# A change to a kernel

A Trainium2 kernel in raw Bass. Each change is traced through the code before it is run; then its result is given, and at the end why.

## The inputs

From the reference program:

~~~python
kernel_name = 'mk_pixart_seq_d4_seqx_r4_4a2764'
~~~

The reference program's inputs, by name, type and shape:

~~~text
x: float32 [2, 1024, 256]
cond_1024: float32 [2, 256]
ctx_1024: float32 [2, 77, 256]
mask_BxS2_bf1: bool [2, 77]
mask_SxS_bk0: bool [1024, 1024]
L0_xcond_adaLN_W: float32 [256, 2304]
L0_xcond_adaLN_b: float32 [2304]
L0_xcond_norm1_w: float32 [256]
L0_xcond_qkv_W: float32 [256, 768]
L0_xcond_attn_out_W: float32 [256, 256]
L0_xcond_normc_w: float32 [256]
L0_xcond_cq_W: float32 [256, 256]
L0_xcond_ck_W: float32 [256, 256]
L0_xcond_cv_W: float32 [256, 256]
L0_xcond_co_W: float32 [256, 256]
L0_xcond_norm2_w: float32 [256]
L0_xcond_mlp_W1: float32 [256, 1024]
L0_xcond_mlp_b1: float32 [1024]
L0_xcond_mlp_W2: float32 [1024, 256]
L0_xcond_mlp_b2: float32 [256]
L1_xcond_W_mod: float32 [256, 1536]
L1_xcond_b_mod: float32 [1536]
L1_xcond_W_qkv: float32 [256, 768]
L1_xcond_b_qkv: float32 [768]
L1_xcond_W_proj: float32 [256, 256]
L1_xcond_b_proj: float32 [256]
L1_xcond_W_qc: float32 [256, 256]
L1_xcond_b_qc: float32 [256]
L1_xcond_W_kvc: float32 [256, 512]
L1_xcond_b_kvc: float32 [512]
L1_xcond_W_cproj: float32 [256, 256]
L1_xcond_b_cproj: float32 [256]
L1_xcond_W_mlp1: float32 [256, 1024]
L1_xcond_b_mlp1: float32 [1024]
L1_xcond_W_mlp2: float32 [1024, 256]
L1_xcond_b_mlp2: float32 [256]
L2_xcond_w_ada: float32 [256, 2304]
L2_xcond_b_ada: float32 [2304]
L2_xcond_w_qkv: float32 [256, 768]
L2_xcond_b_qkv: float32 [768]
L2_xcond_w_so: float32 [256, 256]
L2_xcond_b_so: float32 [256]
L2_xcond_w_q: float32 [256, 256]
L2_xcond_b_q: float32 [256]
L2_xcond_w_kv: float32 [256, 512]
L2_xcond_b_kv: float32 [512]
L2_xcond_w_co: float32 [256, 256]
L2_xcond_b_co: float32 [256]
L2_xcond_w_m1: float32 [256, 2048]
L2_xcond_b_m1: float32 [2048]
L2_xcond_w_m2: float32 [1024, 256]
L2_xcond_b_m2: float32 [256]
L3_xcond_ln1_w: float32 [512, 256]
L3_xcond_ln1_b: float32 [512]
L3_xcond_ln2_w: float32 [512, 256]
L3_xcond_ln2_b: float32 [512]
L3_xcond_ln3_w: float32 [512, 256]
L3_xcond_ln3_b: float32 [512]
L3_xcond_qkv_w: float32 [768, 256]
L3_xcond_sa_out_w: float32 [256, 256]
L3_xcond_q_w: float32 [256, 256]
L3_xcond_k_w: float32 [256, 256]
L3_xcond_v_w: float32 [256, 256]
L3_xcond_ca_out_w: float32 [256, 256]
L3_xcond_ffn_w1: float32 [1024, 256]
L3_xcond_ffn_b1: float32 [1024]
L3_xcond_ffn_w2: float32 [256, 1024]
L3_xcond_ffn_b2: float32 [256]
~~~

## The kernel

This version passes the check below. Parts that the changes do not touch are left out, as marked.

~~~python
from contextlib import ExitStack
import numpy as np
import concourse.bass as bass
from concourse import mybir
BATCH, TOKENS, FEAT = 2, 1024, 256
HEADS, HEAD = 16, 16
CTX = 77
HIDDEN = 1024
TOPK = 16
WINDOW, SHIFT = 128, 64
P = 128
KF = FEAT // P
TILES = TOKENS // P
GROUP = 4
GROUPS = HEADS // GROUP
BLOCK = 512
BLOCKS = TOKENS // BLOCK
PARTS = 6 * HEAD
ROWS = PARTS + 3
PART_OF = {"q": (0, 0, 0, 1, 1, 2), "k": (0, 1, 2, 0, 1, 0)}
VCOLS = 2 * HEAD
A_SLOTS, B_SLOTS, RING = 2, 3, 3
LEAD = 10
NEG = -float(2.0 ** 100)
GONE = -3.0e38
LAYERS = [
    dict(name="L0", eps=1e-5, rope=512, cross_rope=0, mask=True, kind="full", silu_cond=False, act="tanh",
         mod=["adaLN_W"], gates=(2, 5, 8), norms=[(1, 0), (4, 3), (7, 6)]),
    dict(name="L1", eps=1e-6, rope=0, cross_rope=0, mask=False, kind="full", silu_cond=True, act="tanh",
         gates=(2, None, 5), norms=[(1, 0), None, (4, 3)]),
    dict(name="L2", eps=1e-6, rope=0, cross_rope=0, mask=False, kind="window", silu_cond=True, act="swiglu",
         gates=(2, 5, 8), norms=[(1, 0), (4, 3), (7, 6)]),
    dict(name="L3", eps=1e-5, rope=1024, cross_rope=1024, mask=False, kind="full", silu_cond=False, act="erf",
         gates=(None, None, None), norms=[(0, 1), (0, 1), (0, 1)]),
]
NORMS = [(l, i) for l, cfg in enumerate(LAYERS) for i in range(3) if cfg["norms"][i] is not None]
NCOLS = len(NORMS) * 2 * KF
class Step(dict):
    def __getattr__(self, name):
        return self[name]
    def __setattr__(self, name, value):
        self[name] = value
def plan():
    steps = []
    count = dict(m=0, a=1, b=0, c=0, split=0, pv=0, xn=0, xadd=0, group=0, q=0, k=0, od=0, gate=0,
                 ost=0, stats=0, topk=0, mid=0)
    all_groups = []
    turned_topk = []
# ... lines 49 to 52 left out
    def take(kind, n=1):
        count[kind] += n
        return count[kind] - n
    def add(kind, **kw):
        s = Step(kind=kind, **kw)
        steps.append(s)
        return s
    def norm_steps(l, i):
        last = []
        for b in range(BATCH):
            n = take("stats")
            add("stats", l=l, i=i, b=b, stats=n, xadd=count["xadd"])
            for blk in range(BLOCKS):
                s = add("norm", l=l, i=i, b=b, blk=blk, b0=take("b", KF), xn=take("xn"), stats=n)
                turned.append(s.b0 + KF)
                s.xn_b = turned[-3] if len(turned) > 2 else 0
            last.append(s.b0 + KF - 1)
        return last
    def project(l, which, b, hh, blk, ht, rope, whiches_cross):
        s = add("project", l=l, which=which, b=b, hh=hh, blk=blk, ht=ht, bn=take("b"), rope=rope,
                split=take("split"), width=BLOCK, cross=whiches_cross,
                before=projected[which] // BLOCKS)
        projected[which] += 1
        return s
    def rotate(s):
        if s.rope:
            s.an = take("a")
            add("rotate", of=s)
        add("split", of=s)
        if s.blk == BLOCKS - 1:
            buf = s.which
            take(buf)
            add("scratch", of=s)
    def attention(l, cross, ht):
        cfg = LAYERS[l]
        kind = "topk" if cross and cfg["kind"] == "window" else "cross" if cross else cfg["kind"]
        whiches = ("q",) if cross else ("q", "k")
        first, second = [], []
        groups = []
        for n in range(BATCH * GROUPS):
            g = Step(l=l, cross=cross, akind=kind, b=n // GROUPS, g=n % GROUPS, local=n, n=take("group"))
            g.m = take("m") if kind != "topk" else None
# ... lines 95 to 97 left out
        def projection_items(b, hh):
            return [("project", b, hh, w, blk) for w in whiches for blk in range(BLOCKS)]
        spread = {"full": {0: [(0, 1)], 1: [(1, 0)], 2: [(1, 1)]},
                  "window": {0: [(0, 1)], 1: [(1, 0)], 2: [(1, 1)]},
                  "cross": {0: [(0, 1), (1, 0)], 1: [(1, 1)]},
                  "topk": {0: [(0, 1)], 1: [(1, 0), (1, 1)]}}[kind]
        first += projection_items(0, 0) + [("flush",)]
        for g in groups:
            first.append(("load", g))
            units = {"full": GROUP * TILES, "window": GROUP, "cross": TILES // 2, "topk": 0}[kind]
# ... lines 108 to 116 left out
            if kind != "topk":
# ... lines 118 to 126 left out
        pos = 0
        emitted = {}
        unsplit = []
        def do_first():
            nonlocal pos
            item = first[pos]
            pos += 1
            if item[0] == "project":
                _, b, hh, which, blk = item
                s = project(l, which, b, hh, blk, ht[b], cfg["cross_rope" if cross else "rope"], cross)
                if unsplit:
                    rotate(unsplit.pop())
                unsplit.append(s)
                return 0
            if item[0] == "flush":
                rotate(unsplit.pop())
                return 0
            if item[0] == "load":
                g = item[1]
                g.written = {w: count[w] for w in whiches}
                g.before = all_groups[g.n - RING] if g.n >= RING else None
                filled[g.slot] += len(whiches)
                g.filled = filled[g.slot]
                add("load", g=g)
                return 0
            if item[0] == "first":
                _, g, u = item
                add("first", g=g, u=u, an=take("a"))
                g.last_a = count["a"] - 1
                return 1
            g = item[1]
            g.max_b = take("b")
            maxima[g.slot] += 1
            g.max_filled = maxima[g.slot]
            add("max", g=g, m=g.m)
            emitted[g.n] = True
            return 0
        def run_first(units, until=None):
            nonlocal pos
            done = 0
            while pos < len(first):
                if until is not None:
                    if until in emitted:
                        return
                elif done >= units:
                    if first[pos][0] not in ("max", "project", "flush"):
                        return
                done += do_first()
        per_group = {"full": GROUP * TILES, "window": GROUP, "cross": TILES // 2, "topk": 0}[kind]
        total_steps = BLOCKS * (TILES if kind == "full" else 1)
        per_step = per_group // total_steps if per_group else 0
        lead = LEAD if kind == "full" else per_group
        if kind == "topk":
            while pos < len(first) and not (first[pos][0] == "load" and first[pos][1].local >= 2):
                do_first()
        else:
            run_first(0, until=groups[0].n)
            run_first(lead)
# ... lines 185 to 187 left out
        def tick():
            for item in list(late):
                item[0] -= 1
                if item[0] <= 0:
                    late.remove(item)
                    item[1]()
        def emit_pv():
            nonlocal pending
            if pending is None:
                return
            s = pending
            pending = None
            take("pv")
            if s.kt == 0:
                s.g.cn = take("c")
            s.cn = s.g.cn
            add("pv", of=s)
            if s.last:
                s.ost = take("ost")
                add("out_stage", of=s)
        def turn_topk():
            nonlocal pending
            if not unturned:
                return
            k = unturned.pop()
            k.bn = take("b", 2)
            k.ep_b = turned_topk[-1] if turned_topk else 0
            turned_topk.append(k.bn + 2)
            add("topk_turn", of=k)
            if k.t == TILES // BLOCKS // 2 - 1:
                k.of.last_b = count["b"] - 1
                pending = k.of
                emit_pv()
        unturned = []
        def out_of(g):
            s = add("dense", l=l, b=g.b, hh=g.g // 2, n=take("od"), ost=g.ost_last, akind=kind)
            late.append([1, lambda: add("reciprocal", of=s)])
            late.append([3 if kind == "full" else 2, lambda: add("normalise", of=s)])
            if g.g == GROUPS - 1:
                def out():
                    for u in range(TILES // 2):
                        add("out", l=l, cross=cross, b=g.b, u=u, an=take("a"), od=count["od"], xadd=take("xadd"),
                            gate=gates_seen)
                late.append([6 if kind == "full" else 3, out])
        for item in second:
            if item[0] == "v":
                g = item[1]
                emit_pv()
# ... lines 236 to 239 left out
            elif item[0] == "second":
                _, g, qh, kt, last = item
                if kind == "topk":
                    while pos < len(first) and not (first[pos][0] == "load" and first[pos][1].local > g.local + 1):
# ... lines 244 to 247 left out
                if kind == "topk":
                    for t in range(TILES // BLOCKS // 2):
                        k = add("topk", of=s, g=g, qh=qh, t=t, an=take("a"), n=take("topk"))
# ... lines 251 to 260 left out
                if kind != "topk":
                    pending = s
                tick()
            else:
                g = item[1]
                if kind == "topk":
                    turn_topk()
                emit_pv()
                g.ost_last = count["ost"] - 1
                g.pv_last = count["pv"] - 1
                if g.g % 2 == 1:
                    out_of(g)
# ... lines 273 to 275 left out
    for l, cfg in enumerate(LAYERS):
# ... lines 277 to 307 left out
        def down(h):
            for u in range(BLOCK // P // 2):
                add("down", l=l, b=h.b, blk=h.blk, u=u, an=take("a"), xadd=take("xadd"), par=h.par,
                    hid_b=h.hid_b, hid_a=h.hid_a, gate=gates_seen)
            if l == len(LAYERS) - 1:
                add("store", b=h.b, blk=h.blk, xadd=count["xadd"])
# ... lines 314 to 324 left out
def blocks_kernel(nc, ins, out):
    f32, bf16, u8 = mybir.dt.float32, mybir.dt.bfloat16, mybir.dt.uint8
    ALU, ACT, AX = mybir.AluOpType, mybir.ActivationFunctionType, mybir.AxisListType
    steps, total = plan()
    ctx = ExitStack()
    with ctx:
        def sb(name, shape, dt=f32):
            return ctx.enter_context(nc.sbuf_tensor(name, shape, dt))
        def sem(name):
            return ctx.enter_context(nc.semaphore(name))
        X = sb("x_tok", [P, BATCH * TILES, FEAT])
        HT = sb("h_feat", [P, KF, BATCH, TOKENS])
        RINGS = sb("rings", [P, 2, RING * GROUP * TOKENS // 2])
        Q6 = RINGS[:, 0, :].bitcast(bf16).rearrange("p (s h t) -> p s h t", s=RING, h=GROUP)
        K6 = RINGS[:, 1, :].bitcast(bf16).rearrange("p (s h t) -> p s h t", s=RING, h=GROUP)
        KC = RINGS[:, 1, :].bitcast(bf16).rearrange("p (s t) -> p s t", s=RING)[:, :, 0:HEADS * 80]\
            .rearrange("p s (h t) -> p s h t", t=80)
        WORK = sb("work", [P, 5120])
        RAW = WORK[:, 0:1024].rearrange("p (s t) -> p s t", s=2)
        ROT = WORK[:, 1024:1536]
        CTN = WORK[:, 1536:1536 + KF * BATCH * CTX].rearrange("p (k t) -> p k t", k=KF)
        SPLIT = {w: WORK[:, o:o + 1536].bitcast(bf16).rearrange("p (j t) -> p j t", j=3)
                 for w, o in (("q", 2048), ("k", 3584))}
        HID = [RINGS[:, 0, 0:4096].rearrange("p (j t) -> p j t", j=HIDDEN // P),
               WORK[:, 0:4096].rearrange("p (j t) -> p j t", j=HIDDEN // P)]
        VA = sb("v_and_ones", [P, TILES, HEADS, VCOLS])
        PT = sb("probs", [P, 2, GROUP, BLOCK])
        XN = PT[:, 0, :, :].rearrange("p (s c) t -> p s (c t)", s=2).rearrange("p s (c t) -> p s c t", t=FEAT)
        OST = sb("out_stage", [P, 2, BLOCK])
        DEN = sb("denominators", [P, TOKENS])
        GW = DEN[:, 0:KF * FEAT].rearrange("p (k f) -> p k f", k=KF)
        WR = sb("w_mlp", [P, 8192])
        MASKT = WR[:, 0:4096].bitcast(bf16).rearrange("p (t q) -> p t q", t=TILES)
        MASKQ = WR[:, 4096:8192].bitcast(bf16).rearrange("p (t q) -> p t q", t=TILES)
        W2 = WR[:, 4096:6144].rearrange("p (k f) -> p k f", k=HIDDEN // P)
        ROPE_L3 = WR[:, 6144:8192].rearrange("p (c t) -> p c t", c=2)
        NSC = 2 * GROUP * CTX
        TS = WR[:, 6144:6144 + 2 * NSC].rearrange("p (s i k) -> p s i k", s=2, k=CTX)
        EP = WR[:, 6144 + 2 * NSC:6144 + 3 * NSC].rearrange("p (i k) -> p i k", k=CTX)
        S3 = RINGS[:, 1, 4096:4096 + 2 * NSC].rearrange("p (s i k) -> p s i k", s=2, k=CTX)
        WQKV = sb("w_qkv", [P, KF, 3 * FEAT])
        WO = sb("w_out", [P, KF, FEAT])
        WCQ = sb("w_cross_q", [P, KF, FEAT])
        WCKV = sb("w_cross_kv", [P, KF, 2 * FEAT])
        MISC = sb("rope0_or_context", [P, 1024])
        ROPE_L0 = MISC[:, :].rearrange("p (c t) -> p c t", c=2)
        CTOK = MISC[0:CTX, 0:512].rearrange("p (b f) -> p b f", b=BATCH)
        CNRM = MISC[0:CTX, 512:1024].rearrange("p (b f) -> p b f", b=BATCH)
        GB = sb("gates", [P, BATCH, 2, FEAT])
        TMP = sb("branch_out", [P, 2, FEAT])
        BB = sb("row_biases", [P, 3, FEAT])
        CTXT = sb("ctx_feat", [P, KF, BATCH * CTX])
        IDF = sb("ident_f", [P, P])
        IDB = sb("ident_b", [P, P], bf16)
        ROTM = sb("rot_matrix", [P, P])
        COND = sb("cond", [P, 2, KF, BATCH])
        MODC = sb("mod_cols", [P, NCOLS, BATCH])
        MODB = sb("mod_bias_and_weight", [P, 2, NCOLS])
        COLS = sb("bias_cols", [P, 4, 24])
        STAT = sb("bn_stats", [P, TILES, 6])
        MV = sb("mean_var", [P, BATCH, TILES, 2])
        RSTD = sb("rstd", [P, BATCH, TILES])
        NM = sb("row_max", [P, 2, GROUP * TILES])
        NT = sb("neg_max", [GROUP * TILES, 2, P])
        MS = sb("neg_max_parts", [GROUP * TILES, 2, 3, P], bf16)
        JUNK = sb("masked_scores", [P, TOKENS], bf16)
        M8 = WORK[:, 1848:1976].rearrange("p (s i k) -> p s i k", s=2, k=8)
        M8B = WORK[:, 1976:2040].rearrange("p (i k) -> p i k", k=8)
        MROW = WORK[0:1, 1848:1848 + CTX].bitcast(bf16).rearrange("p (b t) -> p b t", b=BATCH)
        MCOL = sb("kv_mask_col", [CTX, BATCH])
        ONE = WORK[0:1, 1928:1928 + P // 2].bitcast(bf16)
        PA = ctx.enter_context(nc.psum_tensor("ring_a", [P, A_SLOTS, 1024], f32))
        PB = ctx.enter_context(nc.psum_tensor("ring_b", [P, B_SLOTS, BLOCK], f32))
        PC = ctx.enter_context(nc.psum_tensor("ring_c", [P, BLOCK], f32))
        QK_SCR = {w: nc.dram_tensor(f"scr_{w}", [BATCH, HEADS, 6, HEAD, TOKENS], bf16, kind="Internal").ap()
                  for w in "qk"}
        KC_SCR = nc.dram_tensor("scr_ctx_k", [HEADS, 6, HEAD, BATCH * CTX], bf16, kind="Internal").ap()
        MX_SCR = nc.dram_tensor("scr_max", [2, 3, GROUP * TILES, P], bf16, kind="Internal").ap()
        R_SCR = nc.dram_tensor("scr_recip", [2, 8, TOKENS], f32, kind="Internal").ap()
        O_SCR = nc.dram_tensor("scr_out", [BATCH, HEADS, VCOLS, TOKENS], f32, kind="Internal").ap()
        a_full, a_evac = sem("ring_a_filled"), sem("ring_a_evacuated")
        b_full, b_evac = sem("ring_b_filled"), sem("ring_b_evacuated")
        c_evac = sem("ring_c_evacuated")
# ... lines 408 to 410 left out
        k_ones, mask_ready = sem("k_ones_ready"), sem("mask_bias_ready")
# ... lines 412 to 422 left out
        od_in, norm_done, x_add = sem("dense_out_in"), sem("out_normalised"), sem("residual_added")
        tk_sel, tk_arg, tk_exp = sem("top_k_marked"), sem("top_k_arguments"), sem("top_k_exps")
# ... lines 425 to 427 left out
        def bcast(ap, n):
            return ap.unsqueeze(1).broadcast_to([ap.shape[0], n, ap.shape[-1]])
        def w1_view(l):
            n = 2 * HIDDEN if LAYERS[l]["act"] == "swiglu" else HIDDEN
            return WR[:, 0:KF * n].rearrange("p (k f) -> p k f", k=KF)
        def mod_col(l, i, s, kf):
            return (NORMS.index((l, i)) * 2 + s) * KF + kf
        rope_of = {0: ROPE_L0, 3: ROPE_L3}
        def rope_cols(s, c):
            t = rope_of[s.l][:, c, :]
            if s.which == "ck":
                return bcast(t[:, 0:CTX], BATCH)
            at = (s.blk * BLOCK) % s.rope
            return t[:, at:at + BLOCK]
        def tok_view(ap, s):
            return ap[:, 0:s.width].rearrange("p (b t) -> p b t", b=BATCH) if s.which == "ck" else ap[:, 0:s.width]
        def keys_of(g):
            return CTX if g.cross else P
        block = ctx.enter_context(nc.Block())
        @block.sync
        def _(sp):
            def weight(name, dst, src):
                sp.dma_start(dst, src).then_inc(w_in[name], 16)
            def kp(w):
                return w.rearrange("(k p) f -> p k f", p=P)
            def row(v):
                return v.rearrange("(o f) -> o f", o=1).broadcast_to([P, v.shape[0]])
# ... lines 455 to 461 left out
            MODW = RINGS[:, :, :].rearrange("p a t -> p (a t)")[:, 0:KF * NCOLS // KF * FEAT]\
# ... lines 463 to 573 left out
        def _(pe):
            def need_a(n):
                if n >= A_SLOTS:
                    pe.wait_ge(a_evac, n - A_SLOTS + 1)
                return PA[:, n % A_SLOTS, :]
            def need_b(n):
                if n >= B_SLOTS:
                    pe.wait_ge(b_evac, n - B_SLOTS + 1)
                return PB[:, n % B_SLOTS, :]
            mm = nc.tensor.matmul
            MODW = RINGS[:, :, :].rearrange("p a t -> p (a t)")[:, 0:KF * NCOLS // KF * FEAT]\
# ... lines 585 to 597 left out
            for s in steps:
# ... lines 599 to 665 left out
                elif s.kind in ("first", "topk"):
                    g = s.g
                    pe.wait_ge(ring_in[g.slot], 16 * g.filled)
                    if g.cross:
                        pe.wait_ge(kc_in, 32 * (g.l + 1))
# ... lines 671 to 676 left out
                    elif g.akind == "window":
                        for w in range(TILES):
                            last = mm(ps[:, w * P:(w + 1) * P], Q6[0:PARTS, g.slot, s.u, w * P:(w + 1) * P],
                                      K6[0:PARTS, g.slot, s.u, w * P:(w + 1) * P], start=True, stop=True)
                    else:
                        pair = s.u if s.kind == "first" else s.qh * 2 + s.t
# ... lines 683 to 694 left out
                elif s.kind == "max":
                    pe.wait_ge(a_evac, s.g.last_a + 1)
                    nc.tensor.transpose(need_b(s.g.max_b)[0:GROUP * TILES, 0:P], NM[:, s.m % 2, :], IDF[:])\
                        .then_inc(b_full, 1)
                elif s.kind == "scores":
                    s, h0, bn = s.of, s.h0, s.bn
                    g = s.g
                    pe.wait_ge(max_in[g.slot], 16 * g.max_filled)
                    pe.wait_ge(k_ones, 2 if g.l == 3 else 1)
                    if g.akind == "full" and LAYERS[g.l]["mask"]:
                        pe.wait_ge(mask_ready, 4)
                    q0 = s.qh * BLOCK
                    for h in (h0, h0 + 1):
                        ps = need_b(bn + h - h0)
                        if g.akind == "full":
                            masked = LAYERS[g.l]["mask"]
                            if masked:
                                mm(ps[:, :], IDB[:], MASKT[:, s.kt, q0:q0 + BLOCK], start=True, stop=False)
                            last = mm(ps[:, :], K6[0:ROWS, g.slot, h, s.kt * P:(s.kt + 1) * P],
                                      Q6[0:ROWS, g.slot, h, q0:q0 + BLOCK], start=not masked, stop=True)
                        elif g.akind == "window":
                            for i in range(BLOCK // WINDOW):
                                w = q0 + i * P
                                last = mm(ps[:, i * P:(i + 1) * P], K6[0:ROWS, g.slot, h, w:w + P],
                                          Q6[0:ROWS, g.slot, h, w:w + P], start=True, stop=True)
                        else:
                            last = mm(ps[0:CTX, :], KC[0:ROWS, g.b, g.g * GROUP + h, 0:CTX],
                                      Q6[0:ROWS, g.slot, h, q0:q0 + BLOCK], start=True, stop=True)
                        last.then_inc(b_full, 1)
                elif s.kind == "topk_turn":
                    k = s.of
                    pe.wait_ge(tk_exp, k.n + 1)
                    for t in range(2):
                        ps = need_b(k.bn + t)
                        for h in range(GROUP):
                            last = nc.tensor.transpose(ps[0:CTX, h * P:(h + 1) * P], EP[:, t * GROUP + h, :], IDF[:])
                        last.then_inc(b_full, 1)
                elif s.kind == "pv":
                    s = s.of
                    g, n = s.g, keys_of(s.g)
                    pe.wait_ge(b_evac, s.last_b + 1)
                    pe.wait_ge(a_evac, s.v_a + 1)
                    if s.kt == 0 and s.cn:
                        pe.wait_ge(c_evac, s.cn)
# ... lines 739 to 782 left out
        def _(act):
            def from_b(n):
                act.wait_ge(b_full, n + 1)
                return PB[:, n % B_SLOTS, :]
# ... lines 787 to 790 left out
            for s in steps:
# ... lines 792 to 827 left out
                elif s.kind == "max":
                    ps = from_b(s.g.max_b)
                    if s.m >= 2:
                        act.wait_ge(max_split, s.m - 1)
                    f(NT[:, s.m % 2, :], ps[0:GROUP * TILES, 0:P], ACT.Copy, scale=-1.0).then_inc(b_evac, 1)
                elif s.kind == "scores":
                    s, h0, bn = s.of, s.h0, s.bn
                    n = keys_of(s.g)
                    for h in (h0, h0 + 1):
                        ps = from_b(bn + h - h0)
                        if s.pv >= 2:
                            act.wait_ge(pv_done, s.pv - 1)
                        kw = dict(bias=MCOL[:, s.g.b:s.g.b + 1]) if s.g.cross and LAYERS[s.g.l]["mask"] else {}
                        f(PT[0:n, s.pv % 2, h, :], ps[0:n, :], ACT.Exp, **kw).then_inc(b_evac, 1)
                elif s.kind == "topk_turn":
                    k = s.of
                    act.wait_ge(tk_arg, k.n + 1)
                    f(EP, EP, ACT.Exp).then_inc(tk_exp, 1)
                    if k.of.pv >= 2:
                        act.wait_ge(pv_done, k.of.pv - 1)
                    for t in range(2):
                        ps = from_b(k.bn + t)
                        at = (k.t * 2 + t) * P
                        f(PT[0:CTX, k.of.pv % 2, :, at:at + P], ps[0:CTX, :].rearrange("p (h t) -> p h t", h=GROUP),
                          ACT.Copy).then_inc(b_evac, 1)
                elif s.kind == "out_stage":
                    s = s.of
                    act.wait_ge(pv_done, s.pv + 1)
                    if s.ost >= 2:
                        act.wait_ge(ost_out[s.ost % 2], 16 * (s.ost // 2))
                    f(OST[:, s.ost % 2, :], PC[:, :], ACT.Copy).then_inc(c_evac, 1)
                elif s.kind == "up":
                    ps = from_b(s.bn)
                    fn = {"tanh": ACT.Gelu_apprx_tanh, "erf": ACT.Gelu, "swiglu": ACT.Silu}[LAYERS[s.l]["act"]]
                    f(HID[s.par][:, s.j, :], ps, fn, bias=COLS[:, s.l, 8 + s.j:9 + s.j]).then_inc(b_evac, 1)
        @block.vector
        def _(dve):
            chain = [0]
            def link(ins_):
                chain[0] += 1
                ins_.then_inc(dve_step, 1)
                dve.wait_ge(dve_step, chain[0])
            def from_a(n):
                dve.wait_ge(a_full, n + 1)
                return PA[:, n % A_SLOTS, :]
            v = nc.vector
            def variance(var, eps):
                v.tensor_scalar(var, var, eps, None, ALU.add).then_inc(stats_ready, 1)
            def rstd(y, var, t, n):
                dve.wait_ge(rstd_ready, n + 1)
                link(v.reciprocal(y, y))
                link(v.tensor_tensor(t, y, y, ALU.mult))
                link(v.tensor_tensor(t, t, var, ALU.mult))
                link(v.tensor_scalar(t, t, -0.5, 1.5, ALU.mult, ALU.add))
                link(v.tensor_tensor(y, y, t, ALU.mult))
# ... lines 883 to 901 left out
            for s in steps:
# ... lines 903 to 967 left out
                elif s.kind in ("v", "ctx_v"):
# ... lines 969 to 975 left out
                    for t in range(nt):
                        bias = BB[0:n, 2, :].rearrange("p (h d) -> p h d", h=HEADS)
                        last = v.tensor_tensor(dst[:, t], src[:, t], bias, ALU.add)
                    last.then_inc(a_evac, 1)
                elif s.kind == "first":
                    g = s.g
                    ps = from_a(s.an)
                    if g.akind == "full" and LAYERS[g.l]["mask"]:
                        dve.wait_ge(mask_ready, 4)
                        h, t = s.u // TILES, s.u % TILES
                        dve.wait_ge(a_evac, s.an)
                        v.tensor_tensor_reduce(out=JUNK[:], in0=ps, in1=MASKQ[:, t, :], scale=1.0, scalar=-3.4e38,
                                               op0=ALU.add, op1=ALU.max, accum_out=NM[:, g.m % 2, s.u:s.u + 1])\
                            .then_inc(a_evac, 1)
                    elif g.akind == "full":
                        v.tensor_reduce(NM[:, g.m % 2, s.u:s.u + 1], ps, AX.X, ALU.max).then_inc(a_evac, 1)
                    elif g.akind == "window":
                        v.tensor_reduce(NM[:, g.m % 2, s.u * TILES:(s.u + 1) * TILES],
                                        ps.rearrange("p (w k) -> p w k", k=P), AX.X, ALU.max).then_inc(a_evac, 1)
                    else:
                        o = NM[:, g.m % 2, :].rearrange("p (h q) -> p q h", h=GROUP)
                        i_ = ps.rearrange("p (q h k) -> p q h k", q=2, k=P)
                        for t in range(2):
                            last = v.tensor_reduce(o[:, 2 * s.u + t, :], i_[:, t, 0:GROUP, 0:CTX], AX.X, ALU.max)
                        last.then_inc(a_evac, 1)
                elif s.kind == "topk":
                    p2 = s.n % 2
                    ps = from_a(s.an).rearrange("p (q h k) -> p q h k", q=2, k=P)
                    if s.n >= 2:
                        dve.wait_ge(tk_arg, s.n - 1)
                    for t in range(2):
                        last = v.tensor_copy(TS[:, p2, t * GROUP:(t + 1) * GROUP, :], ps[:, t, 0:GROUP, 0:CTX])
                    last.then_inc(a_evac, 1)
                    dve.wait_ge(a_evac, s.an + 1)
                    for i in range(8):
                        last = v.max(M8[:, p2, i, :], TS[:, p2, i, :])
# ... lines 1012 to 1018 left out
                    for i in range(8):
                        last = v.match_replace(S3[:, p2, i, :], M8B[:, i, :], S3[:, p2, i, :], GONE)
                    last.then_inc(tk_sel, 1)
                    dve.wait_ge(tk_sel, s.n + 1)
                elif s.kind == "reciprocal":
                    s = s.of
                    dve.wait_ge(den_in, 16 * (s.n + 1))
                    v.reciprocal(DEN[:, 0:TOKENS // HEAD], DEN[:, 0:TOKENS // HEAD]).then_inc(recip_done, 1)
                elif s.kind == "normalise":
                    s = s.of
                    dve.wait_ge(od_in, s.need)
                    v.tensor_tensor(HT[:, s.hh, s.b, :], HT[:, s.hh, s.b, :], DEN[:], ALU.mult).then_inc(norm_done, 1)
                elif s.kind in ("out", "down"):
# ... lines 1032 to 1046 left out
        def _(pool):
            chain = [0]
            def link(ins_):
                chain[0] += 1
                ins_.then_inc(pool_step, 1)
                pool.wait_ge(pool_step, chain[0])
# ... lines 1053 to 1055 left out
            for n, (dst, src) in enumerate(((MASKT, raw[:, 0:2048].bitcast(u8).rearrange("p (t q) -> p t q", t=TILES)),
# ... lines 1057 to 1059 left out
                (g_.tensor_scalar(dst, src, -1.0, -NEG, ALU.add, ALU.mult)
                 .then_inc(mask_ready, 1))
                pool.wait_ge(mask_ready, n + 1)
            pool.wait_ge(a_evac, 1)
            g_.memset(K6[PARTS:P, :, :, :], 1.0).then_inc(k_ones, 1)
            pool.wait_ge(k_ones, 1)
            for s in steps:
                if s.kind == "gate":
                    if s.l == 2 and s.i == 2:
                        g_.memset(K6[PARTS:P, 2, :, :], 1.0).then_inc(k_ones, 1)
                        pool.wait_ge(k_ones, 2)
                elif s.kind == "max":
                    p2 = s.m % 2
                    pool.wait_ge(b_evac, s.g.max_b + 1)
                    r, parts = NT[:, p2, :], MS[:, p2]
                    link(g_.tensor_copy(parts[:, 0, :], r))
                    link(g_.tensor_tensor(out=r, in0=r, in1=parts[:, 0, :], op=ALU.subtract))
                    link(g_.tensor_copy(parts[:, 1, :], r))
                    g_.tensor_tensor(out=parts[:, 2, :], in0=r, in1=parts[:, 1, :], op=ALU.subtract)\
                        .then_inc(max_split, 1)
                    pool.wait_ge(max_split, s.m + 1)
                    pool.dma_start(MX_SCR[p2].rearrange("j r t -> r j t"), MS[:, p2]).then_inc(mx_out, 16)
                    pool.wait_ge(mx_out, 16 * (s.m + 1))
                    pool.dma_start(Q6[PARTS:ROWS, s.g.slot].rearrange("p h t -> p (h t)"),
                                   MX_SCR[p2].rearrange("j r t -> j (r t)")).then_inc(max_in[s.g.slot], 16)
                elif s.kind == "topk":
                    p2 = s.n % 2
                    pool.wait_ge(tk_sel, s.n + 1)
                    link(g_.tensor_scalar(S3[:, p2], S3[:, p2], GONE * 0.9, -1.0e30, ALU.is_gt, ALU.mult))
                    if s.n:
                        pool.wait_ge(b_full, s.ep_b)
                    m = M8[:, p2, :, 0:1].broadcast_to([P, 8, CTX])
                    link(g_.tensor_tensor(out=EP, in0=TS[:, p2], in1=m, op=ALU.subtract))
                    g_.tensor_tensor(out=EP, in0=EP, in1=S3[:, p2], op=ALU.add).then_inc(tk_arg, 1)
                    pool.wait_ge(tk_arg, s.n + 1)
                elif s.kind in ("out", "down"):
                    i = 2 if s.kind == "down" else int(s.cross)
                    pool.wait_ge(a_evac, s.an + 1)
                    if LAYERS[s.l]["gates"][i] is not None:
                        pool.wait_ge(gate_ready, s.gate)
                        link(g_.tensor_tensor(out=TMP[:], in0=TMP[:], in1=bcast(GB[:, s.b, 1, :], 2), op=ALU.add))
                    t0 = s.b * TILES + (s.blk * 4 if s.kind == "down" else 0) + s.u * 2
                    g_.tensor_tensor(out=X[:, t0:t0 + 2, :], in0=X[:, t0:t0 + 2, :], in1=TMP[:], op=ALU.add)\
                        .then_inc(x_add, 1)
                    pool.wait_ge(x_add, s.xadd + 1)
def kernel(**inputs):
    import concourse.bacc as bacc
# ... lines 1107 to 1110 left out
    def cols(v):
        return v.reshape(-1, P).T
    def rope_table(n, repeat):
        inv = 1.0 / 10000.0 ** (np.arange(0, HEAD, 2, dtype=f32) / f32(HEAD))
        ang = np.outer(np.concatenate([inv, inv]), np.arange(n, dtype=f32)).astype(f32)
        sign = np.concatenate([-np.ones(HEAD // 2), np.ones(HEAD // 2)])[:, None]
        return np.stack([np.tile(np.cos(ang), (8, 1)), np.tile(np.sin(ang) * sign, (8, 1))], 1).astype(f32)
# ... lines 1118 to 1120 left out
    L = {l: (lambda n, l=l: a[f"L{l}_xcond_{n}"]) for l in range(4)}
# ... lines 1122 to 1180 left out
    for name, v in d.items():
        v = np.ascontiguousarray(v)
        arrays["in_" + name] = v
        aps[name] = nc.dram_tensor("in_" + name, v.shape, mybir.dt.from_np(v.dtype), kind="ExternalInput").ap()
    out = nc.dram_tensor("out_x", (BATCH, TOKENS, FEAT), mybir.dt.float32, kind="ExternalOutput").ap()
# ... lines 1186 to 1189 left out
~~~

## The check

Each version is built for the chip and then run in the instruction-level simulator with its race detector on. The run must end, and the outputs must be finite and agree with the reference within bounds. A version can fail by a data race, a semaphore race, a deadlock, NaN or inf, wrong values, a read of memory that it has not written, or a refusal by the build. The simulator fills memory that was never written with NaN and refuses most reads of bytes that still belong to an earlier tile. The race detector takes semaphore waits and drains, with what follows from them, as order. Queue order serves between TensorE's matmuls and transposes, except in the row-tile case below; on another engine it does not order a compute instruction's write after an earlier compute instruction's read, whatever the distance. It also counts as data races, when nothing orders them, two engines on one PSUM bank and 32-partition quadrant, reads included; two matmuls from different row tiles of one tiling mode into one bank and quadrant; and two Pool instructions in which different Q7 cores both read or both write the same 16 partitions, the cores being counted from each operand's start partition. A wait on an engine's compute instruction covers its earlier compute instructions. Most reads of SBUF or PSUM bytes last written under another tensor's name are refused, padding included.

## Change 1, to the kernel above

~~~diff
--- before.py
+++ after.py
@@ -43,7 +43,7 @@
 def plan():
     steps = []
     count = dict(m=0, a=1, b=0, c=0, split=0, pv=0, xn=0, xadd=0, group=0, q=0, k=0, od=0, gate=0,
-                 ost=0, stats=0, topk=0, mid=0)
+                 ost=0, stats=0, topk=0, mid=0, sel=0)
     all_groups = []
     turned_topk = []
     projected = dict(q=0, k=0)
@@ -85,26 +85,26 @@
             add("scratch", of=s)
     def attention(l, cross, ht):
         cfg = LAYERS[l]
-        kind = "topk" if cross and cfg["kind"] == "window" else "cross" if cross else cfg["kind"]
+        kind = "cross" if cross else cfg["kind"]
+        select = cross and cfg["kind"] == "window"
+        direct = kind != "full"
         whiches = ("q",) if cross else ("q", "k")
         first, second = [], []
         groups = []
         for n in range(BATCH * GROUPS):
             g = Step(l=l, cross=cross, akind=kind, b=n // GROUPS, g=n % GROUPS, local=n, n=take("group"))
-            g.m = take("m") if kind != "topk" else None
+            g.select = select
+            g.m = None if direct else take("m")
             g.slot = g.n % RING
             groups.append(g)
             all_groups.append(g)
         def projection_items(b, hh):
             return [("project", b, hh, w, blk) for w in whiches for blk in range(BLOCKS)]
-        spread = {"full": {0: [(0, 1)], 1: [(1, 0)], 2: [(1, 1)]},
-                  "window": {0: [(0, 1)], 1: [(1, 0)], 2: [(1, 1)]},
-                  "cross": {0: [(0, 1), (1, 0)], 1: [(1, 1)]},
-                  "topk": {0: [(0, 1)], 1: [(1, 0), (1, 1)]}}[kind]
+        spread = {0: [(0, 1)], 1: [(1, 0)], 2: [(1, 1)]}
         first += projection_items(0, 0) + [("flush",)]
         for g in groups:
             first.append(("load", g))
-            units = {"full": GROUP * TILES, "window": GROUP, "cross": TILES // 2, "topk": 0}[kind]
+            units = 0 if direct else GROUP * TILES
             items = [i for b, hh in spread.get(g.local, []) for i in projection_items(b, hh)]
             gap = max(1, units // len(items)) if items else 1
             for u in range(units):
@@ -114,7 +114,7 @@
             first += items
             if g.local in spread:
                 first.append(("flush",))
-            if kind != "topk":
+            if not direct:
                 first.append(("max", g))
         for g in groups:
             if g.g == 0 and not cross:
@@ -172,16 +172,13 @@
                     if first[pos][0] not in ("max", "project", "flush"):
                         return
                 done += do_first()
-        per_group = {"full": GROUP * TILES, "window": GROUP, "cross": TILES // 2, "topk": 0}[kind]
-        total_steps = BLOCKS * (TILES if kind == "full" else 1)
-        per_step = per_group // total_steps if per_group else 0
-        lead = LEAD if kind == "full" else per_group
-        if kind == "topk":
+        per_step = GROUP // BLOCKS
+        if direct:
             while pos < len(first) and not (first[pos][0] == "load" and first[pos][1].local >= 2):
                 do_first()
         else:
             run_first(0, until=groups[0].n)
-            run_first(lead)
+            run_first(LEAD)
         vlast = count["a"] - 1
         pending = None
         late = []
@@ -211,14 +208,20 @@
                 return
             k = unturned.pop()
             k.bn = take("b", 2)
-            k.ep_b = turned_topk[-1] if turned_topk else 0
             turned_topk.append(k.bn + 2)
             add("topk_turn", of=k)
             if k.t == TILES // BLOCKS // 2 - 1:
                 k.of.last_b = count["b"] - 1
                 pending = k.of
                 emit_pv()
+                if k.of.qh == BLOCKS - 1:
+                    end_of(k.g)
         unturned = []
+        def end_of(g):
+            g.ost_last = count["ost"] - 1
+            g.pv_last = count["pv"] - 1
+            if g.g % 2 == 1:
+                out_of(g)
         def out_of(g):
             s = add("dense", l=l, b=g.b, hh=g.g // 2, n=take("od"), ost=g.ost_last, akind=kind)
             late.append([1, lambda: add("reciprocal", of=s)])
@@ -239,15 +242,19 @@
                 vlast = count["a"] - 1
             elif item[0] == "second":
                 _, g, qh, kt, last = item
-                if kind == "topk":
-                    while pos < len(first) and not (first[pos][0] == "load" and first[pos][1].local > g.local + 1):
+                if direct:
+                    while qh == 0 and pos < len(first) and not (
+                            first[pos][0] == "load" and first[pos][1].local > g.local + 2):
                         do_first()
                 elif g.n not in emitted:
                     run_first(0, until=g.n)
                 s = Step(g=g, qh=qh, kt=kt, last=last, v_a=vlast)
-                if kind == "topk":
+                if direct:
                     for t in range(TILES // BLOCKS // 2):
-                        k = add("topk", of=s, g=g, qh=qh, t=t, an=take("a"), n=take("topk"))
+                        k = add("topk", of=s, g=g, qh=qh, t=t, an=take("a"), n=take("topk"),
+                                sel=take("sel") if select else None,
+                                before=turned_topk[-1] if turned_topk else 0)
+                        k.before_turn = unturned[0] if unturned else None
                         turn_topk()
                         unturned.append(k)
                 else:
@@ -258,18 +265,16 @@
                     run_first(per_step - per_step // 2)
                     emit_pv()
                 s.pv = take("mid")
-                if kind != "topk":
+                if not direct:
                     pending = s
                 tick()
             else:
                 g = item[1]
-                if kind == "topk":
-                    turn_topk()
-                emit_pv()
-                g.ost_last = count["ost"] - 1
-                g.pv_last = count["pv"] - 1
-                if g.g % 2 == 1:
-                    out_of(g)
+                if not direct:
+                    emit_pv()
+                    end_of(g)
+        if direct:
+            turn_topk()
         while late:
             tick()
     gates_seen = 0
@@ -361,6 +366,8 @@
         NSC = 2 * GROUP * CTX
         TS = WR[:, 6144:6144 + 2 * NSC].rearrange("p (s i k) -> p s i k", s=2, k=CTX)
         EP = WR[:, 6144 + 2 * NSC:6144 + 3 * NSC].rearrange("p (i k) -> p i k", k=CTX)
+        EX = RINGS[:, 1, 4096:4096 + 2 * NSC].rearrange("p (s i k) -> p s i k", s=2, k=CTX)
+        EW = WR[:, 0:2048].rearrange("p (s k) -> p s k", s=2)
         S3 = RINGS[:, 1, 4096:4096 + 2 * NSC].rearrange("p (s i k) -> p s i k", s=2, k=CTX)
         WQKV = sb("w_qkv", [P, KF, 3 * FEAT])
         WO = sb("w_out", [P, KF, FEAT])
@@ -675,11 +682,12 @@
                             last = mm(ps[:, half * BLOCK:(half + 1) * BLOCK], Q6[0:PARTS, g.slot, h, t * P:(t + 1) * P],
                                       K6[0:PARTS, g.slot, h, half * BLOCK:(half + 1) * BLOCK], start=True, stop=True)
                     elif g.akind == "window":
-                        for w in range(TILES):
-                            last = mm(ps[:, w * P:(w + 1) * P], Q6[0:PARTS, g.slot, s.u, w * P:(w + 1) * P],
-                                      K6[0:PARTS, g.slot, s.u, w * P:(w + 1) * P], start=True, stop=True)
+                        for i in range(8):
+                            h, w = 2 * s.t + i // 4, s.qh * BLOCK + i % 4 * P
+                            last = mm(ps[:, i * P:(i + 1) * P], Q6[0:PARTS, g.slot, h, w:w + P],
+                                      K6[0:PARTS, g.slot, h, w:w + P], start=True, stop=True)
                     else:
-                        pair = s.u if s.kind == "first" else s.qh * 2 + s.t
+                        pair = s.qh * 2 + s.t
                         if g.l == 0:
                             pe.wait_ge(mask_ready, 4)
                         for t in range(2):
@@ -700,34 +708,30 @@
                     s, h0, bn = s.of, s.h0, s.bn
                     g = s.g
                     pe.wait_ge(max_in[g.slot], 16 * g.max_filled)
-                    pe.wait_ge(k_ones, 2 if g.l == 3 else 1)
-                    if g.akind == "full" and LAYERS[g.l]["mask"]:
+                    pe.wait_ge(k_ones, g.l + 1)
+                    if LAYERS[g.l]["mask"]:
                         pe.wait_ge(mask_ready, 4)
                     q0 = s.qh * BLOCK
                     for h in (h0, h0 + 1):
                         ps = need_b(bn + h - h0)
-                        if g.akind == "full":
-                            masked = LAYERS[g.l]["mask"]
-                            if masked:
-                                mm(ps[:, :], IDB[:], MASKT[:, s.kt, q0:q0 + BLOCK], start=True, stop=False)
-                            last = mm(ps[:, :], K6[0:ROWS, g.slot, h, s.kt * P:(s.kt + 1) * P],
-                                      Q6[0:ROWS, g.slot, h, q0:q0 + BLOCK], start=not masked, stop=True)
-                        elif g.akind == "window":
-                            for i in range(BLOCK // WINDOW):
-                                w = q0 + i * P
-                                last = mm(ps[:, i * P:(i + 1) * P], K6[0:ROWS, g.slot, h, w:w + P],
-                                          Q6[0:ROWS, g.slot, h, w:w + P], start=True, stop=True)
-                        else:
-                            last = mm(ps[0:CTX, :], KC[0:ROWS, g.b, g.g * GROUP + h, 0:CTX],
-                                      Q6[0:ROWS, g.slot, h, q0:q0 + BLOCK], start=True, stop=True)
+                        masked = LAYERS[g.l]["mask"]
+                        if masked:
+                            mm(ps[:, :], IDB[:], MASKT[:, s.kt, q0:q0 + BLOCK], start=True, stop=False)
+                        last = mm(ps[:, :], K6[0:ROWS, g.slot, h, s.kt * P:(s.kt + 1) * P],
+                                  Q6[0:ROWS, g.slot, h, q0:q0 + BLOCK], start=not masked, stop=True)
                         last.then_inc(b_full, 1)
                 elif s.kind == "topk_turn":
                     k = s.of
                     pe.wait_ge(tk_exp, k.n + 1)
                     for t in range(2):
                         ps = need_b(k.bn + t)
-                        for h in range(GROUP):
-                            last = nc.tensor.transpose(ps[0:CTX, h * P:(h + 1) * P], EP[:, t * GROUP + h, :], IDF[:])
+                        for i in range(4):
+                            if k.g.akind == "window":
+                                last = nc.tensor.transpose(ps[:, i * P:(i + 1) * P],
+                                                           EW[:, k.n % 2, (t * 4 + i) * P:(t * 4 + i + 1) * P], IDF[:])
+                            else:
+                                e = EP if k.g.select else EX[:, k.n % 2]
+                                last = nc.tensor.transpose(ps[0:CTX, i * P:(i + 1) * P], e[:, t * GROUP + i, :], IDF[:])
                         last.then_inc(b_full, 1)
                 elif s.kind == "pv":
                     s = s.of
@@ -837,19 +841,25 @@
                         ps = from_b(bn + h - h0)
                         if s.pv >= 2:
                             act.wait_ge(pv_done, s.pv - 1)
-                        kw = dict(bias=MCOL[:, s.g.b:s.g.b + 1]) if s.g.cross and LAYERS[s.g.l]["mask"] else {}
-                        f(PT[0:n, s.pv % 2, h, :], ps[0:n, :], ACT.Exp, **kw).then_inc(b_evac, 1)
+                        f(PT[0:n, s.pv % 2, h, :], ps[0:n, :], ACT.Exp).then_inc(b_evac, 1)
                 elif s.kind == "topk_turn":
                     k = s.of
-                    act.wait_ge(tk_arg, k.n + 1)
-                    f(EP, EP, ACT.Exp).then_inc(tk_exp, 1)
+                    if k.g.select:
+                        act.wait_ge(tk_arg, k.sel + 1)
+                    else:
+                        act.wait_ge(a_evac, k.an + 1)
+                    e = EW[:, k.n % 2] if k.g.akind == "window" else EP if k.g.select else EX[:, k.n % 2]
+                    f(e, e, ACT.Exp).then_inc(tk_exp, 1)
                     if k.of.pv >= 2:
                         act.wait_ge(pv_done, k.of.pv - 1)
                     for t in range(2):
                         ps = from_b(k.bn + t)
-                        at = (k.t * 2 + t) * P
-                        f(PT[0:CTX, k.of.pv % 2, :, at:at + P], ps[0:CTX, :].rearrange("p (h t) -> p h t", h=GROUP),
-                          ACT.Copy).then_inc(b_evac, 1)
+                        if k.g.akind == "window":
+                            f(PT[:, k.of.pv % 2, 2 * k.t + t, :], ps, ACT.Copy).then_inc(b_evac, 1)
+                        else:
+                            at = (k.t * 2 + t) * P
+                            f(PT[0:CTX, k.of.pv % 2, :, at:at + P], ps[0:CTX, :].rearrange("p (h t) -> p h t", h=GROUP),
+                              ACT.Copy).then_inc(b_evac, 1)
                 elif s.kind == "out_stage":
                     s = s.of
                     act.wait_ge(pv_done, s.pv + 1)
@@ -987,22 +997,26 @@
                         v.tensor_tensor_reduce(out=JUNK[:], in0=ps, in1=MASKQ[:, t, :], scale=1.0, scalar=-3.4e38,
                                                op0=ALU.add, op1=ALU.max, accum_out=NM[:, g.m % 2, s.u:s.u + 1])\
                             .then_inc(a_evac, 1)
-                    elif g.akind == "full":
+                    else:
                         v.tensor_reduce(NM[:, g.m % 2, s.u:s.u + 1], ps, AX.X, ALU.max).then_inc(a_evac, 1)
-                    elif g.akind == "window":
-                        v.tensor_reduce(NM[:, g.m % 2, s.u * TILES:(s.u + 1) * TILES],
-                                        ps.rearrange("p (w k) -> p w k", k=P), AX.X, ALU.max).then_inc(a_evac, 1)
-                    else:
-                        o = NM[:, g.m % 2, :].rearrange("p (h q) -> p q h", h=GROUP)
-                        i_ = ps.rearrange("p (q h k) -> p q h k", q=2, k=P)
-                        for t in range(2):
-                            last = v.tensor_reduce(o[:, 2 * s.u + t, :], i_[:, t, 0:GROUP, 0:CTX], AX.X, ALU.max)
-                        last.then_inc(a_evac, 1)
+                elif s.kind == "topk" and not s.g.select:
+                    p2 = s.n % 2
+                    n = P if s.g.akind == "window" else CTX
+                    ps = from_a(s.an).rearrange("p (q h k) -> p q h k", q=2, k=P)[:, :, 0:GROUP, 0:n]
+                    e = (EW[:, p2].rearrange("p (i k) -> p i k", k=P) if n == P else EX[:, p2])
+                    for t in range(2):
+                        last = v.tensor_reduce(NM[:, p2, t * 4:t * 4 + 4], ps[:, t], AX.X, ALU.max)
+                    link(last)
+                    dve.wait_ge(b_full, s.before)
+                    for t in range(2):
+                        m = NM[:, p2, t * 4:t * 4 + 4].unsqueeze(2).broadcast_to([P, 4, n])
+                        last = v.tensor_tensor(e[:, t * 4:t * 4 + 4, :], ps[:, t], m, ALU.subtract)
+                    last.then_inc(a_evac, 1)
                 elif s.kind == "topk":
-                    p2 = s.n % 2
+                    p2 = s.sel % 2
                     ps = from_a(s.an).rearrange("p (q h k) -> p q h k", q=2, k=P)
-                    if s.n >= 2:
-                        dve.wait_ge(tk_arg, s.n - 1)
+                    if s.sel >= 2:
+                        dve.wait_ge(tk_arg, s.sel - 1)
                     for t in range(2):
                         last = v.tensor_copy(TS[:, p2, t * GROUP:(t + 1) * GROUP, :], ps[:, t, 0:GROUP, 0:CTX])
                     last.then_inc(a_evac, 1)
@@ -1019,7 +1033,7 @@
                     for i in range(8):
                         last = v.match_replace(S3[:, p2, i, :], M8B[:, i, :], S3[:, p2, i, :], GONE)
                     last.then_inc(tk_sel, 1)
-                    dve.wait_ge(tk_sel, s.n + 1)
+                    dve.wait_ge(tk_sel, s.sel + 1)
                 elif s.kind == "reciprocal":
                     s = s.of
                     dve.wait_ge(den_in, 16 * (s.n + 1))
@@ -1065,9 +1079,10 @@
             pool.wait_ge(k_ones, 1)
             for s in steps:
                 if s.kind == "gate":
-                    if s.l == 2 and s.i == 2:
+                    if s.l < 3 and s.i == 2:
+                        pool.wait_ge(x_add, s.xadd)
                         g_.memset(K6[PARTS:P, 2, :, :], 1.0).then_inc(k_ones, 1)
-                        pool.wait_ge(k_ones, 2)
+                        pool.wait_ge(k_ones, s.l + 2)
                 elif s.kind == "max":
                     p2 = s.m % 2
                     pool.wait_ge(b_evac, s.g.max_b + 1)
@@ -1082,16 +1097,16 @@
                     pool.wait_ge(mx_out, 16 * (s.m + 1))
                     pool.dma_start(Q6[PARTS:ROWS, s.g.slot].rearrange("p h t -> p (h t)"),
                                    MX_SCR[p2].rearrange("j r t -> j (r t)")).then_inc(max_in[s.g.slot], 16)
-                elif s.kind == "topk":
-                    p2 = s.n % 2
-                    pool.wait_ge(tk_sel, s.n + 1)
+                elif s.kind == "topk" and s.g.select:
+                    p2 = s.sel % 2
+                    pool.wait_ge(tk_sel, s.sel + 1)
                     link(g_.tensor_scalar(S3[:, p2], S3[:, p2], GONE * 0.9, -1.0e30, ALU.is_gt, ALU.mult))
-                    if s.n:
-                        pool.wait_ge(b_full, s.ep_b)
+                    if s.before_turn is not None:
+                        pool.wait_ge(b_full, s.before_turn.bn + 2)
                     m = M8[:, p2, :, 0:1].broadcast_to([P, 8, CTX])
                     link(g_.tensor_tensor(out=EP, in0=TS[:, p2], in1=m, op=ALU.subtract))
                     g_.tensor_tensor(out=EP, in0=EP, in1=S3[:, p2], op=ALU.add).then_inc(tk_arg, 1)
-                    pool.wait_ge(tk_arg, s.n + 1)
+                    pool.wait_ge(tk_arg, s.sel + 1)
                 elif s.kind in ("out", "down"):
                     i = 2 if s.kind == "down" else int(s.cross)
                     pool.wait_ge(a_evac, s.an + 1)
~~~

### Trace

1. Hunks in order.
 - `count` gains `sel`.
 - `attention`: the kind is now full, window or cross, with `select` for L2's cross and `direct` for every kind but full. `spread`, `units` and the `max` items change.
 - Lead: direct kinds emit loads 0 and 1 first.
 - `turn_topk` calls the new `end_of` when a group's last half is turned.
 - `second`: loads run two groups ahead; `topk` steps carry `sel`, `before` and `before_turn`.
 - The group-end item does nothing for direct kinds; one `turn_topk()` follows the whole loop.
 - New views: EX (RINGS side 1, words 4096 to 5327) and EW (WR words 0 to 2047).
 - PE: window scores in query-major form; `k_ones` waits `g.l + 1`; new transposes.
 - ACT: Exp in place on EW, EX or EP, then copies to PT.
 - DVE: max and subtract into EX or EW, through NM.
 - Pool: ones memset at the i==2 gate of L0, L1 and L2; `sel` numbering for selection.

2. View sizes. NSC = 2*4*77 = 616, so EX spans 4096 to 5328 of 6144 words, which is K6 slot 2 (2048 words a slot). KC is indexed by `g.b`, slots 0 and 1 only, so it stays clear of EX. EW is 2 x 1024 words. For L2, W1 occupies WR words 0 to 4095; when L2's W1 is loaded is decided in left-out sync lines, and is left open.

3. Does EX destroy the ones rows of K6 slot 2? It writes all 128 partitions, so yes. Counts: initial memset 1, L0 gate 2, L1 gate 3, L2 gate 4. PE waits `g.l + 1`: 1 for L0, 2 for L1, 4 for L3. Pool's `s.l + 2` agrees. `s.xadd` on a gate step is set in left-out lines. Pool has already waited `x_add` in its preceding `out` steps, so the memset comes after the cross branch if the gate step follows it.

4. Is reuse of EX or EW ordered? At `topk` n, past the first of an attention branch, the list `turned_topk` ends with n-2, since n-1 is still in `unturned`. DVE waits `b_full >= bn(n-2)+2`, both transposes of the buffer with the same parity. That closes the write after read, and the turn of n-2 precedes topk n on PE, so no cycle arises.

5. NM with the same parity: the subtract of n-2 reads NM and step n's reduce writes it. `from_a(s.an)` waits on a matmul group that PE issued after `a_evac >= an-1`, which covers ring index an-2 and everything before it. The read-after-write inside one step is closed by `link(last)`. Operands are legal: one PSUM input each, and SBUF outputs.

6. Exp and transposes. ACT waits `a_evac >= k.an+1` (or `tk_arg >= k.sel+1`), PE waits `tk_exp >= k.n+1`, and turns go in order of n. The EP wait through `before_turn.bn + 2` names the turn of n-1, which PE reaches after topk n's matmuls without needing Pool's result for n. No cycle.

7. Window indexing: t=1, qh=1, i=5 gives h=3, w=512+128=640. The transpose of column block t*4+i goes to PT head `2*k.t + t`, columns i*128. It matches. The removed `MCOL` bias served L0's cross; the mask matmul that would replace it is in left-out lines after `if g.l == 0`.

8. Loads two ahead. Load g+2 reuses the slot of g-1. If sync waits for g-1's last pv, that pv needs earlier loads, the earlier OST output, ACT and DVE, none of which waits for load g+2, so sync is not waited on in a circle. Projections: (0,1) follows load 0, (1,0) load 1, (1,1) load 2; loads 4 and 6 therefore find their data projected.

9. Now the delay of the last turn at a group boundary, for L2's window self-attention. The last step of group 3 is qh=1, t=1. The code does `add("topk"...)`, `turn_topk()` (turning t=0), then `unturned.append(k)`. So t=1 of group 3's second half stays unturned. The end item now has only `if not direct:`, where the old code had `emit_pv()`; for a direct kind nothing happens.

10. What comes next in `second`? Group 4 has `g.g == 0 and not cross`, so a v item precedes its scores. The handler prints `g = item[1]`, `emit_pv()`, lines left out, `vlast = count["a"] - 1`. Can `emit_pv()` flush group 3? `pending` is set for direct kinds only inside `turn_topk`, after t=1 is turned. It is None here, so `emit_pv` returns at once. The left-out lines are unchanged from code in which turning happened only for a cross branch, which has no v items.

11. Is VA separate per batch? `VA = sb("v_and_ones", [P, TILES, HEADS, VCOLS])` has no batch axis. Batch 1's values go to the same eight tiles as batch 0's.

12. Resulting PE order: v projections of batch 1; topk (group 4, qh 0, t 0); topk_turn of (group 3, qh 1, t 1); pv of group 3, second half. That pv should read batch 0's V, tiles 4 to 7. DVE meanwhile, in its `s.kind in ("v", "ctx_v")` branch, writes VA with `v.tensor_tensor(dst[:, t], src[:, t], bias, ALU.add)`.

13. What orders that pv with DVE's writes? Its waits: `b_evac >= s.last_b+1` (ACT copies of group 3), `a_evac >= s.v_a+1`, where `v_a` is batch 0's `vlast`, and possibly `c_evac`. The turn before it waits `tk_exp` of group 3's exp, which ACT starts on `a_evac >= k.an+1`, an index below the v steps. Topk of group 4 has index an = vlast+1, and `need_a` waits `a_evac >= an-1`, covering index an-2 = vlast-1. The last v step, index vlast, need not have been evacuated. So DVE's write of the last VA tiles and PE's read of them have no edge in that direction.

14. Could DVE wait for that pv before writing? The v branch's waits are left out. If its count comes from `count["pv"]` when the v step is planned, which the preceding `emit_pv()` suggests, it stops one short and the race stands. If instead it counted group 3's last pv, DVE would stall, `need_a` for group 4 would stall PE before the pv, and the result would be a deadlock. Neither leaves a correct run: tiles evacuated earlier already hold batch 1's V, so values are wrong as well.

15. The same boundary elsewhere: before cross attention the final `turn_topk()` runs after the loop, so batch 1's last half is safe. In cross branches there is no v item between groups. The fault belongs to L2's self-attention, groups 3 and 4.

16. Weighing. EX, EW, NM, EP and `k_ones` close on printed waits, with WR's load time open. The dropped flush before batch 1's v does not close: batch 0's last probability-times-V product is issued after V has begun to be replaced. The likeliest first report is an unordered VA write on DVE against a TensorE read; wrong values would follow, and a deadlock is the alternative if the hidden wait counts that pv.

Verdict before the run: it fails with a data race (chance of passing: 5 in 100).

### Result

The version failed with a data race.

~~~text
RaceCondition: Single-core race (core 0)
READ(v_and_ones) without proper synchronization with prior op WRITE(v_and_ones) which is DVE instruction #1940, but this READ is only synchronized with DVE instructions through #1939.
Prior Instruction I-30845 : DVE TensorTensor wait:S[ring_a_filled]>=679 out=[dt.float32@v_and_ones_set+2048:[[4096, 128], [32, 16], [1, 16]]] in=[dt.float32@ring_a_set:[[2048, 128], [1, 256]], dt.float32@row_biases_set+512:[[768, 128], [1, 256]]] op=AluOpType.add 
Current Instruction I-13103 :  PE Matmult wait:S[ring_c_evacuated]>=71 out=[dt.float32@ring_c_set:[[512, 32], [1, 128]]] in=[dt.float32@probs_set+2048:[[4096, 128], [1, 128]], dt.float32@v_and_ones_set+2432:[[4096, 128], [1, 32]]] start_tensor_calc=True stop_tensor_calc=True tile_size=(128, 32) tile_position=(0, 0) 
~~~

## Trying a fix

Step 12 found this fault. The matmul reading `v_and_ones` and waiting on `ring_c_evacuated` is the postponed product; DVE instruction #1940, waiting for `ring_a_filled` at 679, is the V write after which that read is ordered only through #1939. The last turn must precede the new V.

~~~diff
--- before.py
+++ after.py
@@ -236,4 +236,5 @@
             if item[0] == "v":
                 g = item[1]
+                turn_topk()
                 emit_pv()
                 for u in range(2):
~~~

The flush puts group 3's last turn, product and `end_of` before batch 1's V, the last two in the order the kernel had before the change, and V's wait for `ring_a_filled` likely covers the product, which PE now issues before V's matmuls. Full attention has nothing in `unturned`. The next `before` names the turn just issued, which precedes the new score matmuls on PE, so no circle arises. The remaining risk is a later fault, chiefly L2's W1 load against `EW`, whose time is not printed. Chance of passing: 82 in 100.

The patched version passed the check.

The pass confirms that issuing the last turn and product before batch 1's V cures the fault; the patched version was not run on a chip. That DVE waits for this product rests on a left-out line, as the forecast's "likely" admits. The patch gives up, at this boundary only, the overlap of the last turn with group 4's first `topk`. The feared clash of W1 with `EW` was not reported.

## Why change 1 failed

The deciding rule is the check's: a read and a write on two engines need a chain of waits. Before the change, window steps set `pending = s`, and `emit_pv()` in the group-end item issued the product before the next `v` item. The Trainium skill's overview ("Trainium Architecture — The Big Picture") calls unsynchronised access between engines a real hazard, so a chip could multiply by batch 1's V.

The trace in hindsight. Steps 9 to 13 decided it. Step 13's arithmetic, "covering index an-2 = vlast-1", agrees with the message: order reaches #1939, the DVE instruction just before the last `v` step's first write.

Step 14 is false in "tiles evacuated earlier already hold batch 1's V, so values are wrong as well". A `v` step fills 1024 words of ring A, four tiles of 256. The evacuation waited for covers tiles 0 to 3, while this product reads tiles 4 to 7, as step 12 says; wrong values are possible, not shown.

Step 14's guess that the count "stops one short" rests on left-out lines; the race speaks against the deadlock alternative. The load time of W1 against EW (step 2) and the loads' waits (step 8) stayed unseen; the patched version passes with them unchanged.

To carry over. When a change delays the last consumer of a pipeline by one step, look at each boundary where the shared operand is rewritten. Check that the writer waits for the pending step, and that nothing this step needs stands behind that wait. Flushing the step before the writer is planned and its count taken is one way.
